# Two-layer graph network: masked multi-head attention, then gated graph attention

A Trainium2 kernel in raw Bass, and a series of changes to it. Each change is traced through the code, then its result is given.

The kernel takes 32 graphs of 256 nodes as 16 pairs, and each engine runs its own program in which one body serves up to four pairs at once: one whose input is prepared (`pn`), one in the first layer (`p0`), and two in parts of the second (`p1`, `p2`). A `Fori` loop covers the steady state, with unrolled bodies ahead of it and behind it. Weights and activations are split into a high part and a low remainder, and `chunk_product` forms three matmuls per 128-row chunk into one of eight PSUM banks. `Signal` semaphores, counted as `p * per + k`, order the engines; most fills of shared banks are counted on `use0` and `use1` from the table `USES`. Before the first pair, scalar and vector build the weight parts, and `consts.sem`, with three increments of 1, holds tensor and scalar back until the constants are written.

## The inputs

The reference program's inputs, by name, type and shape:

~~~text
x: float32 [32, 256, 384]
adj: bool [32, 256, 256]
L0_gnn_Wq: float32 [384, 384]
L0_gnn_bq: float32 [384]
L0_gnn_Wk: float32 [384, 384]
L0_gnn_bk: float32 [384]
L0_gnn_Wv: float32 [384, 384]
L0_gnn_bv: float32 [384]
L0_gnn_Wf: float32 [384, 384]
L0_gnn_bf: float32 [384]
L1_gnn_W: float32 [12, 384, 32]
L1_gnn_b: float32 [32]
L1_gnn_w_src: float32 [12, 32, 1]
L1_gnn_w_dst: float32 [12, 32, 1]
L1_gnn_H_w: float32 [384, 384]
L1_gnn_H_b: float32 [384]
~~~

## The kernel

This version passes the check below. Parts that the changes do not touch are left out, as marked.

~~~python
import concourse.bass as bass
from concourse import mybir
F32 = mybir.dt.float32
F32R = mybir.dt.float32r
BF16 = mybir.dt.bfloat16
U8 = mybir.dt.uint8
ALU = mybir.AluOpType
ACT = mybir.ActivationFunctionType
AX = mybir.AxisListType
P = 128
GRAPHS, NODES, H = 32, 256, 384
PAIRS = GRAPHS // 2
T = 2 * NODES // P
W = T * P
KC = H // P
NH, HD = 6, 64
AH, OD = 12, 32
E1 = OD + 1
UNITS = 2 * NH
SLOTS = 10
PROJECTIONS = [("Q", c) for c in range(KC)] + [("K", c) for c in range(KC)] + [("V", t) for t in range(T)]
STEPS = UNITS + 3
FIRST = 9
EARLY = 6
GATE = 3
FACTORS = (6, 7, 9, 11)
EPS = 1e-5
MASKED = -9000000000000000.0
LEAK = 0.2
SHIFT = 40.0
def unit(n):
    c, g, side = n // 4, (n // 2) % 2, n % 2
    return c, g, side, 2 * c + side
class Signal:
    def __init__(self, nc, name, per):
        self.sem, self.per = nc.alloc_semaphore(name), per
    def upto(self, p, k):
        return p * self.per + k
def due(p, k):
    return not isinstance(p, int) or p > 0 or (p == 0 and k > 0)
class Chain:
    def __init__(self, nc, name):
        self.sem, self.per, self.count = nc.alloc_semaphore(name), None, 0
    def start(self, p):
        if self.per is None and self.count:
            self.per = self.count
        assert isinstance(p, int) and p == 0 or self.per is not None
        self.count = 0
    def link(self, eng, ins, p):
        self.count += 1
        ins.then_inc(self.sem, 1)
        eng.wait_ge(self.sem, (0 if isinstance(p, int) and p == 0 else p * self.per) + self.count)
def _banks():
    layer0 = [("A", c) for c in range(KC)] + PROJECTIONS + [("E", c) for c in range(KC)]
# ... lines 55 to 77 left out
def graph_layers(nc, x, adj, adjT, Wq, Wk, Wv, Wf, W1, HwT, bq, bk, bv, bf, gb, w_src, w_dst, Hb, out):
# ... lines 79 to 82 left out
    def sb(name, shape, dt=F32):
        return nc.alloc_sbuf_tensor(name, shape, dt)
# ... lines 85 to 122 left out
    G = sb("G", [P, 2, 2, AH, E1])
# ... lines 124 to 127 left out
    X = sb("X", [P, T, 3, 2, AH, E1], BF16)
# ... lines 129 to 134 left out
    bank = [nc.alloc_psum_tensor(f"bank{b}", [P, 512], F32) for b in range(8)]
    ctx = bank[3]
    acc = [bank[6], bank[7]]
    def sig(name, per):
        return Signal(nc, name, per)
# ... lines 140 to 169 left out
    chain_a2, chain_d2 = Chain(nc, "chain_a2"), Chain(nc, "chain_d2")
    def bank_of(name, k):
        return bank[USES[name, k][0]]
    def filled(name, k):
        return USES[name, k][1] + 1
    def read(name, k):
        return {
            "A": (lo_done, k + 1), "Q": (q_done, k + 1), "K": (k_done, k + 1), "V": (v_done, k + 1),
            "S": (exp_done, 2 * k + 2), "PT": (pt_done, k + 1), "D": (y_done, k + 1),
            "E": (lo2_done, k + 1), "h": (h1_done, k + 1), "gate": (gl_done, k + 1), "sT": (sT_done, 1),
            "SR": (m_done, k + 1), "acc": (acc_out, 2 * T),
        }[name]
    def before(p, name, k):
        b, _, earlier = USES[name, k]
        if earlier[1:] == ("pair before",):
            what = ("acc", 0) if b in (6, 7) else earlier[0]
            return (*read(*what), p - 1)
        if earlier[0][0] == "E":
            return (*read(*earlier[1]), p) if isinstance(p, int) and p == 0 else (*read(*earlier[0]), p - 1)
        return (*read(*earlier[0]), p)
    def used_before(p, name, k):
        signal, count, pair = before(p, name, k)
        return due(pair, count)
    def reader_done(p, name, k):
        signal, count, pair = before(p, name, k)
        return signal.sem, signal.upto(pair, count)
    def seg(n):
        return slice(n * P, (n + 1) * P)
    def gat(n):
        return n // 6, 2 * (n % 6)
    waited = nc.alloc_semaphore("waited")
    def settle(eng):
        eng.sem_inc(waited, 1)
    def sync_body(sp, pn, p0, p1, p2):
# ... lines 204 to 214 left out
        if p2 is not None:
            for g in range(2):
                sp.wait_ge(out_done.sem, out_done.upto(p2, 2 * g + 2))
                settle(sp)
                sp.dma_start(out_v[p2, :, 2 * g:2 * g + 2, :],
                             hy[:, 2 * g:2 * g + 2, :]).then_inc(stored[g].sem, 16)
        if p0 is not None:
            if due(p0 - 1, 2):
# ... lines 223 to 227 left out
    def chunk_product(o, c, stat_hi, stat_lo, mov_hi, mov_lo):
        nc.tensor.matmul(o, stat_hi, mov_hi, start=c == 0, stop=False, skip_group_check=True)
        nc.tensor.matmul(o, stat_hi, mov_lo, start=False, stop=False, skip_group_check=True)
        return nc.tensor.matmul(o, stat_lo, mov_hi, start=False, stop=c == KC - 1, skip_group_check=True)
    def project_T(o, name, k, c):
        return chunk_product(o[:, :], c, w_hi[name][:, c, seg(k)], w_lo[name][:, c, seg(k)], hT_hi[:, c, :], hT_lo[:, c, :])
    def project(o, name, t, c):
        return chunk_product(o[:, 0:H], c, hT_hi[:, c, seg(t)], hT_lo[:, c, seg(t)], w_hi[name][:, c, :], w_lo[name][:, c, :])
    def tensor_body(pe, p0, p1, p2):
        def s_rows(n, p):
            g, head = gat(n)
            if used_before(p, "SR", n):
                pe.wait_ge(*reader_done(p, "SR", n))
            o = bank_of("SR", n)
            for k in range(2):
                last = nc.tensor.matmul(o[:, k * NODES:(k + 1) * NODES], sel[:, head + k, :],
                                        sT[:, g * NODES:(g + 1) * NODES], start=True, stop=True)
            last.then_inc(use1.sem, 1)
        def gather(n, p):
            g, head = gat(n)
            first = head - head % NH
            if n == 0:
                pe.wait_ge(adjT_done.sem, adjT_done.upto(p, 1))
                pe.wait_ge(gl_done.sem, gl_done.upto(p, T))
                pe.wait_ge(h1_done.sem, h1_done.upto(p, T))
            elif n % 3 == 0:
                pe.wait_ge(acc_out.sem, acc_out.upto(p, 2 * (n // 3)))
            if n % 6 == 0:
                pe.wait_ge(x2_done.sem, x2_done.upto(p, 2 * g + 2))
            if n % 3 == 0:
                for i in range(2):
                    for j in range(2):
                        for part in range(3):
                            nc.tensor.matmul(acc[i][:, NH * E1:2 * NH * E1], adj_p[:, 2 * g + j, seg(i)],
                                             X[:, 2 * g + j, part, 1, first:first + NH, :],
                                             start=j == 0 and part == 0, stop=False, skip_group_check=True)
            pe.wait_ge(m_done.sem, m_done.upto(p, n + 1))
            for k in range(2):
                col = (head + k) % NH
                for i in range(2):
                    o = acc[i][:, 0:2 * NH * E1].rearrange("p (r h e) -> p r h e", r=2, h=NH)[:, :, col, :]
                    for j in range(2):
                        for part in range(3):
                            last = nc.tensor.matmul(o, Mp[:, n % 2, k, j, seg(i)], X[:, 2 * g + j, part, :, head + k, :],
                                                    start=False, stop=False, skip_group_check=True)
            last.then_inc(mm_done.sem, 1)
        def scores(n):
            c, g, side, head = unit(n)
            rows = slice(side * HD, (side + 1) * HD)
            if used_before(p0, "S", n):
                pe.wait_ge(*reader_done(p0, "S", n))
            o = bank_of("S", n)
            if n == 0:
                pe.wait_ge(q_done.sem, q_done.upto(p0, KC))
                pe.wait_ge(k_done.sem, k_done.upto(p0, KC))
                pe.wait_ge(mask_done.sem, mask_done.upto(p0, 1))
            for q in range(2):
                t = 2 * g + q
                o_q = o[:, q * NODES:(q + 1) * NODES]
                nc.tensor.matmul(o_q, qT[rows, c, seg(t)], kT[rows, c, g * NODES:(g + 1) * NODES], start=True, stop=False)
                last = nc.tensor.matmul(o_q, ident_b[:, :], mask[:, t, :], start=False, stop=True)
            last.then_inc(use0.sem, 1)
        def probs_T(n):
            if used_before(p0, "PT", n):
                pe.wait_ge(*reader_done(p0, "PT", n))
            o = bank_of("PT", n)
            for q in range(2):
                pn = (pn0_done, pn1_done)[q]
                pe.wait_ge(pn.sem, pn.upto(p0, n + 1))
                for k in range(2):
                    last = nc.tensor.transpose(o[:, k * NODES + q * P:k * NODES + (q + 1) * P],
                                               probs[:, n % 4, q, seg(k)], ident[:, :])
            last.then_inc(use0.sem, 1)
        def context(n):
            c, g, side, head = unit(n)
            pe.wait_ge(pt_done.sem, pt_done.upto(p0, n + 1))
            if n == 0:
                pe.wait_ge(v_done.sem, v_done.upto(p0, T))
            if n == 0 and due(p0 - 1, KC):
                pe.wait_ge(clo_done.sem, clo_done.upto(p0 - 1, KC))
            if n % 4 == 0 and c > 0:
                pe.wait_ge(clo_done.sem, clo_done.upto(p0, c))
            for k in range(2):
                last = nc.tensor.matmul(ctx[side * HD:(side + 1) * HD, g * NODES:(g + 1) * NODES],
                                        v_sb[:, 2 * g + k, head * HD:(head + 1) * HD], probsT[:, n % 2, k, :],
                                        start=k == 0, stop=k == 1)
            last.then_inc(pv_done.sem, 1)
        if p2 is not None:
            s_rows(EARLY + 1, p2)
        if p0 is not None:
            for c in range(KC):
                if used_before(p0, "A", c):
                    pe.wait_ge(*reader_done(p0, "A", c))
                o = bank_of("A", c)
                for t in range(T):
                    if c == 0:
                        pe.wait_ge(ln1_done.sem, ln1_done.upto(p0, t + 1))
                    last = nc.tensor.transpose(o[:, seg(t)], hn[:, t, seg(c)], ident[:, :])
                last.then_inc(use0.sem, 1)
        if p2 is not None:
            gather(EARLY, p2)
        for slot in range(SLOTS):
            n = EARLY + 1 + slot
            if p2 is not None and n + 1 < UNITS:
                s_rows(n + 1, p2)
            if p0 is not None:
                what, k = PROJECTIONS[slot]
                if isinstance(p0, int) and p0 == 0:
                    pe.wait_ge(w_lo_done.sem, w_names.index("W" + what.lower()) + 1)
                if used_before(p0, what, k):
                    pe.wait_ge(*reader_done(p0, what, k))
                o = bank_of(what, k)
                for c in range(KC):
                    if slot == 0:
                        pe.wait_ge(hi_done.sem, hi_done.upto(p0, c + 1))
                        pe.wait_ge(lo_done.sem, lo_done.upto(p0, c + 1))
                    if what == "V":
                        last = project(o, "Wv", k, c)
                    else:
                        last = project_T(o, {"Q": "Wq", "K": "Wk"}[what], k, c)
                last.then_inc(use0.sem, 1)
            if p2 is not None and n < UNITS:
                gather(n, p2)
        if p1 is not None:
            for c in range(KC):
                if p0 is not None:
                    pe.wait_ge(*reader_done(p0, "E", c))
                o = bank_of("E", c)
                for t in range(T):
                    if c == 0:
                        pe.wait_ge(ln2_done.sem, ln2_done.upto(p1, t + 1))
                    last = nc.tensor.transpose(o[:, seg(t)], hn[:, t, seg(c)], ident[:, :])
                last.then_inc(e_filled.sem, 1)
        for s in range(STEPS):
            if p0 is not None and s < UNITS:
                scores(s)
            for what, name, t in (("h", "W1", s), ("gate", "Hw", s - GATE)):
                if p1 is not None and 0 <= t < T:
                    if used_before(p1, what, t):
                        pe.wait_ge(*reader_done(p1, what, t))
                    for c in range(KC):
                        if s == 0:
                            pe.wait_ge(hi2_done.sem, hi2_done.upto(p1, c + 1))
                            pe.wait_ge(lo2_done.sem, lo2_done.upto(p1, c + 1))
                        last = project(bank_of(what, t), name, t, c)
                    last.then_inc(use1.sem, 1)
            if p0 is not None and 0 <= s - 2 < UNITS:
                probs_T(s - 2)
            if p1 is not None and s == FIRST - 2:
                if used_before(p1, "sT", 0):
                    pe.wait_ge(*reader_done(p1, "sT", 0))
                pe.wait_ge(parts_done.sem, parts_done.upto(p1, 1))
                settle(pe)
                o_b = bank_of("sT", 0)[:, :].bitcast(BF16)
                for t in range(T):
                    last = nc.tensor.transpose(o_b[0:3 * AH, seg(t)], s_parts[:, t, :], ident_b[:, :])
                last.then_inc(use1.sem, 1)
            if p1 is not None and s == FIRST:
                pe.wait_ge(sT_done.sem, sT_done.upto(p1, 1))
            if p1 is not None and 0 <= s - FIRST < EARLY:
                s_rows(s - FIRST, p1)
            if p0 is not None and 0 <= s - 3 < UNITS:
                context(s - 3)
            if p1 is not None and 0 <= s - FIRST - 1 < EARLY - 1:
                gather(s - FIRST - 1, p1)
        def output(t, chunks):
            for c in chunks:
                last = project(bank_of("D", t), "Wf", t, c)
            return last
        if p1 is not None:
            s_rows(EARLY, p1)
        if p0 is not None:
            if isinstance(p0, int) and p0 == 0:
                pe.wait_ge(w_lo_done.sem, len(w_names))
            pe.wait_ge(chi_done.sem, chi_done.upto(p0, KC - 1))
            pe.wait_ge(clo_done.sem, clo_done.upto(p0, KC - 1))
            for t in range(3):
                if used_before(p0, "D", t):
                    pe.wait_ge(*reader_done(p0, "D", t))
                output(t, range(KC - 1))
        if p1 is not None:
            gather(EARLY - 1, p1)
        if p0 is not None:
            pe.wait_ge(chi_done.sem, chi_done.upto(p0, KC))
            pe.wait_ge(clo_done.sem, clo_done.upto(p0, KC))
            for t in range(3):
                output(t, [KC - 1]).then_inc(use0.sem, 1)
            for t in range(3, T):
                pe.wait_ge(*reader_done(p0, "D", t))
                output(t, range(KC)).then_inc(use0.sem, 1)
    def vector_body(dve, pn, p0, p1, p2):
        by_graph = "p (g c) h -> p g c h"
        s_of = sd[:, :, 0:AH]
        d_of = sd[:, :, AH:2 * AH]
        d4 = d_of.rearrange(by_graph, c=2)
        D4 = dmax[:, :].rearrange("p (g h) -> p g h", g=2).unsqueeze(2).broadcast_to([P, 2, 2, AH])
        if pn is not None:
            chain_d0.start(pn)
        if p1 is not None:
            chain_d1.start(p1)
        if p2 is not None:
            chain_d2.start(p2)
        def neighbours(n, p):
            g, head = gat(n)
# ... lines 432 to 434 left out
            elif due(p - 1, UNITS):
                dve.wait_ge(mm_done.sem, mm_done.upto(p - 1, UNITS))
            o = bank_of("SR", n)
            for k in range(2):
                for j in range(2):
                    t = 2 * g + j
                    last = nc.vector.scalar_tensor_tensor(
                        Mp[:, n % 2, k, j, :], o[:, k * NODES:(k + 1) * NODES], d_neg[:, t, head + k:head + k + 1],
                        adj_n[:, t, :], ALU.is_ge, ALU.mult)
            last.then_inc(m_done.sem, 1)
        def acc_leave(q, p):
# ... lines 446 to 452 left out
            for i in range(2):
                t = 2 * g + i
                left, right = acc[i][:, 0:NH * E1], acc[i][:, NH * E1:2 * NH * E1]
                nc.vector.tensor_tensor(part1[:, i, :, :], left.rearrange("p (h e) -> p h e", h=NH),
                                        a_neg[:, t, heads].unsqueeze(2).broadcast_to([P, NH, E1]), ALU.mult)
                nc.vector.tensor_tensor(part2[:, i, :, :], right.rearrange("p (h e) -> p h e", h=NH),
                                        e_out[:, t, 1, heads].unsqueeze(2).broadcast_to([P, NH, E1]),
                                        ALU.mult).then_inc(acc_out.sem, 1)
        def divide(q, p, chain):
            g, hf = q // 2, q % 2
            heads = slice(hf * NH, (hf + 1) * NH)
            for i in range(2):
                dve.wait_ge(num_done.sem, num_done.upto(p, 2 * q + i + 1))
                last = nc.vector.reciprocal(dinv[:, i, :], part1[:, i, :, OD])
            chain.link(dve, last, p)
            for i in range(2):
                nc.vector.tensor_tensor(h1[:, 2 * g + i, heads, :], part1[:, i, :, 0:OD],
                                        dinv[:, i, :].unsqueeze(2).broadcast_to([P, NH, OD]),
                                        ALU.mult).then_inc(f_done.sem, 1)
        def elu(t):
            dve.wait_ge(e1_done.sem, e1_done.upto(p2, t + 1))
            v = h1[:, t, :, :].rearrange("p h e -> p (h e)")
            nc.vector.scalar_tensor_tensor(v, e_sb[:, t % 2, :], -1.0, v, ALU.add, ALU.max).then_inc(elu_done.sem, 1)
        def mix(tiles):
            for t in tiles:
                dve.wait_ge(w1_done.sem, w1_done.upto(p2, t + 1))
                dve.wait_ge(gate_done.sem, gate_done.upto(p2, t + 1))
                v = h1[:, t, :, :].rearrange("p h e -> p (h e)")
                last = nc.vector.scalar_tensor_tensor(v, gl[:, t, :], 1.0, v, ALU.add, ALU.mult)
            chain_d2.link(dve, last, p2)
            for t in tiles:
                v = h1[:, t, :, :].rearrange("p h e -> p (h e)")
                nc.vector.scalar_tensor_tensor(hy[:, t, :], v, 0.5, hy[:, t, :], ALU.mult, ALU.add).then_inc(out_done.sem, 1)
        def context_low(c):
            dve.wait_ge(pv_done.sem, pv_done.upto(p0, 4 * c + 4))
            dve.wait_ge(chi_done.sem, chi_done.upto(p0, c + 1))
            nc.vector.scalar_tensor_tensor(cT_lo[:, c, :], ctx[:, :], bv_c[:, c:c + 1], cT_hi[:, c, :].bitcast(F32),
                                           ALU.add, ALU.subtract).then_inc(clo_done.sem, 1)
        if p0 is not None:
            for c in range(KC):
                dve.wait_ge(use0.sem, use0.upto(p0, filled("A", c)))
                o = bank_of("A", c)
                dve.wait_ge(hi_done.sem, hi_done.upto(p0, c + 1))
                nc.vector.scalar_tensor_tensor(hT_lo[:, c, :], o[:, :], 0.0, hT_hi[:, c, :].bitcast(F32),
                                               ALU.max, ALU.subtract).then_inc(lo_done.sem, 1)
        if p2 is not None:
            neighbours(EARLY + 1, p2)
        for slot in range(SLOTS + 1):
            if p2 is not None and slot in (2, 5):
                acc_leave(slot // 3 + 2, p2)
            if p2 is not None and EARLY + 2 + slot < UNITS:
                neighbours(EARLY + 2 + slot, p2)
            if p1 is not None and slot == 0:
                dve.wait_ge(y_done.sem, y_done.upto(p1, T))
# ... lines 507 to 518 left out
            if p1 is not None and slot == 3:
# ... lines 520 to 523 left out
                for t in range(T):
                    nc.vector.tensor_scalar(hn[:, t, :], y[:, t, :], mv2[:, t, 0:1], rstd2[:, t:t + 1],
                                            ALU.subtract, ALU.mult).then_inc(ln2_done.sem, 1)
            if p2 is not None and slot == 5:
                mix((0, 1))
        if p1 is not None:
            for c in range(KC):
                dve.wait_ge(e_filled.sem, e_filled.upto(p1, c + 1))
                o = bank_of("E", c)
                dve.wait_ge(hi2_done.sem, hi2_done.upto(p1, c + 1))
                nc.vector.scalar_tensor_tensor(hT_lo[:, c, :], o[:, :], 0.0, hT_hi[:, c, :].bitcast(F32),
# ... lines 535 to 537 left out
        for s in range(STEPS):
# ... lines 539 to 544 left out
            if p0 is not None and s < UNITS:
                dve.wait_ge(use0.sem, use0.upto(p0, filled("S", s)))
                o = bank_of("S", s)
                nc.vector.tensor_reduce(nmax[:, s % 4, :], o[:, :].rearrange("p (q k) -> p q k", q=2),
                                        AX.X, ALU.max, negate=True).then_inc(max_done.sem, 1)
            if p0 is not None and 0 <= s - 1 < UNITS:
                n = s - 1
                dve.wait_ge(rinv_done.sem, rinv_done.upto(p0, n + 1))
                nc.vector.tensor_scalar(probs[:, n % 4, 1, :], probs[:, n % 4, 1, :], rinv[:, n % 4, 1:2], None,
                                        ALU.mult).then_inc(pn1_done.sem, 1)
            if p1 is not None and s == FIRST + 4:
                dve.wait_ge(aneg_done.sem, aneg_done.upto(p1, 1))
                acc_leave(0, p1)
            if p1 is not None and 0 <= s - GATE < T:
                t = s - GATE
                dve.wait_ge(use1.sem, use1.upto(p1, filled("gate", t)))
                o = bank_of("gate", t)
                nc.vector.tensor_tensor(gl[:, t, :], o[:, 0:H], Hb_b[:, :], ALU.add).then_inc(gl_done.sem, 1)
            if p1 is not None and 0 <= s - 1 < T:
                t = s - 1
                dve.wait_ge(tw_done.sem, tw_done.upto(p1, t + 1))
                nc.vector.tensor_reduce(sd[:, t, :], tw[:, t % 2, :, :], AX.X, ALU.add).then_inc(sd_done.sem, 1)
            if pn is not None and s == 0:
                dve.wait_ge(x_in.sem, x_in.upto(pn, 16))
# ... lines 569 to 575 left out
            if p1 is not None and s == 2:
                dve.wait_ge(adjT_in.sem, adjT_in.upto(p1, 16))
                nc.vector.tensor_scalar(adj_n[:, :, :], adjT_u[:, :, :], -1.0, None, ALU.mult).then_inc(adjN_done.sem, 1)
            if pn is not None and s == 3:
                dve.wait_ge(stat_done.sem, stat_done.upto(pn, 1))
# ... lines 581 to 586 left out
                for t in range(T):
                    nc.vector.tensor_scalar(hn[:, t, :], x_sb[:, t, :], mv[:, t, 0:1], rstd[:, t:t + 1],
                                            ALU.subtract, ALU.mult).then_inc(ln1_done.sem, 1)
            if p1 is not None and s == 4:
                dve.wait_ge(sd_done.sem, sd_done.upto(p1, T))
# ... lines 592 to 597 left out
                nc.vector.tensor_tensor(sp3[:, :, 2, :], s_rest[:, :, :], sp3[:, :, 1, :], ALU.subtract).then_inc(parts_done.sem, 1)
                nc.vector.tensor_scalar(d_neg[:, :, :], d_of, -1.0, None, ALU.mult).then_inc(dneg_done.sem, 1)
            if p1 is not None and s == 5:
                dve.wait_ge(dmax_done.sem, dmax_done.upto(p1, 1))
# ... lines 602 to 608 left out
            if p1 is not None and s == 6:
                dve.wait_ge(e_done.sem, e_done.upto(p1, 2))
                nc.vector.tensor_scalar(a_neg[:, :, :], e_out[:, :, 0, :], -1.0, None, ALU.mult).then_inc(aneg_done.sem, 1)
            if p1 is not None and s in FACTORS:
                t = FACTORS.index(s)
# ... lines 614 to 637 left out
        for t in range(T):
            if p1 is not None and t == 3:
                neighbours(EARLY, p1)
            if p0 is not None:
# ... lines 642 to 645 left out
                if t == 0 and due(p0 - 1, T):
                    dve.wait_ge(hy_done.sem, hy_done.upto(p0 - 1, T))
                nc.vector.tensor_tensor(y[:, t, :], o[:, 0:H], xb[:, t, :], ALU.add).then_inc(y_done.sem, 1)
    def scalar_body(act, p0, p1, p2):
        flat = "p h e -> p (h e)"
# ... lines 651 to 653 left out
        def context_high(c):
            act.wait_ge(pv_done.sem, pv_done.upto(p0, 4 * c + 4))
            nc.scalar.activation(cT_hi[:, c, :], ctx[:, :], ACT.Identity, bias=bv_c[:, c:c + 1]).then_inc(chi_done.sem, 1)
# ... lines 657 to 661 left out
        for slot in range(SLOTS + 1):
            if p0 is not None and 0 <= slot - 1 < SLOTS:
                what, k = PROJECTIONS[slot - 1]
                act.wait_ge(use0.sem, use0.upto(p0, filled(what, k)))
                o = bank_of(what, k)
                if what == "Q":
# ... lines 668 to 690 left out
        for s in range(STEPS):
# ... lines 692 to 709 left out
            if p1 is not None and s < T:
# ... lines 711 to 717 left out
                if s == 0 and due(p1 - 1, T):
                    act.wait_ge(out_done.sem, out_done.upto(p1 - 1, T))
                nc.scalar.activation(h1[:, s, :, :].rearrange(flat), o[:, 0:H], ACT.Copy).then_inc(h1_done.sem, 1)
            if p0 is not None and 0 <= s - 2 < UNITS:
# ... lines 722 to 743 left out
            if p1 is not None and s == 5:
                act.wait_ge(ein_done.sem, ein_done.upto(p1, 1))
                nc.scalar.activation(e_out[:, :, 0:2, :], e_in[:, :, 0:2, :], ACT.Exp)
                nc.scalar.activation(e_out[:, :, 2, :], e_in[:, :, 2, :], ACT.Exp, bias=shift_c[:, :]).then_inc(e_done.sem, 1)
                nc.scalar.activation(e_leak[:, :, :], e_in[:, :, 2, :], ACT.Exp, scale=LEAK, bias=shift_c[:, :]).then_inc(e_done.sem, 1)
            if p1 is not None and s - 1 in FACTORS:
                t = FACTORS.index(s - 1)
# ... lines 751 to 765 left out
    def gpsimd_body(pool, pn, p0, p1, p2):
# ... lines 767 to 771 left out
        def sum_parts(q, p):
            for i in range(2):
                pool.wait_ge(acc_out.sem, acc_out.upto(p, 2 * q + i + 1))
                nc.gpsimd.tensor_tensor(part1[:, i, :, :].rearrange(flat), part1[:, i, :, :].rearrange(flat),
                                        part2[:, i, :, :].rearrange(flat), ALU.add).then_inc(num_done.sem, 1)
        def add_bias(g, p):
            for t in (2 * g, 2 * g + 1):
                pool.wait_ge(f_done.sem, f_done.upto(p, 4 * g + 2 + t % 2 + 1))
                nc.gpsimd.tensor_tensor(h1[:, t, :, :], h1[:, t, :, :],
                                        gb_b[:, :].unsqueeze(1).broadcast_to([P, AH, OD]), ALU.add).then_inc(v1_done.sem, 1)
        for slot in range(SLOTS + 1):
            if p2 is not None and slot in (2, 5):
# ... lines 784 to 786 left out
            if p0 is not None and slot == 0:
# ... lines 788 to 790 left out
                settle(pool)
                nc.gpsimd.tensor_scalar(mask[:, :, :], adj_u[:, :, :], -MASKED, MASKED, ALU.mult, ALU.add).then_inc(mask_done.sem, 1)
            if p1 is not None and slot == 1:
                pool.wait_ge(stat2_done.sem, stat2_done.upto(p1, 1))
# ... lines 795 to 809 left out
        for s in range(STEPS):
            if pn is not None and s == 1:
                pool.wait_ge(stat_done.sem, stat_done.upto(pn, 1))
                settle(pool)
                chain_p0.link(pool, nc.gpsimd.tensor_scalar(veps[:, :], mv[:, :, 1], EPS, None, ALU.add), pn)
                nc.gpsimd.tensor_tensor(rstd[:, :], veps[:, :], half[:, 0:T], ALU.pow).then_inc(rstd_done.sem, 1)
            if p1 is not None and s < T:
# ... lines 817 to 821 left out
                th_f = th[:, s % 2, :, :].rearrange(flat)
                nc.gpsimd.tensor_tensor(tw[:, s % 2, 0:AH, :].rearrange(flat), th_f, wsrc_b[:, :], ALU.mult)
                nc.gpsimd.tensor_tensor(tw[:, s % 2, AH:2 * AH, :].rearrange(flat), th_f,
                                        wdst_b[:, :], ALU.mult).then_inc(tw_done.sem, 1)
            if p1 is not None and s == 4:
                pool.wait_ge(dm_done.sem, dm_done.upto(p1, 1))
                settle(pool)
                nc.gpsimd.partition_all_reduce(dmax[:, :], dmax2[:, :], P, bass.bass_isa.ReduceOp.max).then_inc(dmax_done.sem, 1)
            if p1 is not None and s in FACTORS:
                t = FACTORS.index(s)
                pool.wait_ge(e_done.sem, e_done.upto(p1, 2))
                pool.wait_ge(h1_done.sem, h1_done.upto(p1, t + 1))
                if t >= 2:
                    pool.wait_ge(x2_done.sem, x2_done.upto(p1, t - 1))
                nc.gpsimd.tensor_tensor(G[:, t % 2, 1, :, 0:OD], h1[:, t, :, :],
                                        e_leak[:, t, :].unsqueeze(2).broadcast_to([P, AH, OD]), ALU.mult).then_inc(g2_done.sem, 1)
            if p1 is not None and s - 1 in FACTORS:
                t = FACTORS.index(s - 1)
                f3 = "p r h e -> p (r h e)"
                pool.wait_ge(x1_done.sem, x1_done.upto(p1, t + 1))
                nc.gpsimd.tensor_tensor(X[:, t, 2, :, :, :].rearrange(f3), G[:, t % 2, :, :, :].rearrange(f3),
                                        X[:, t, 1, :, :, :].rearrange(f3), ALU.subtract).then_inc(x2_done.sem, 1)
            if p1 is not None and s == FACTORS[-1] + 2:
# ... lines 845 to 848 left out
                for t in range(T):
                    nc.gpsimd.tensor_tensor(hy[:, t, :], hr[:, t, :], y[:, t, :], ALU.add).then_inc(hy_done.sem, 1)
            if p1 is not None and s == FIRST + 4:
                sum_parts(0, p1)
        if p1 is not None:
            sum_parts(1, p1)
    shift_c = sb("shift_c", [P, 1])
    block = nc.Block()
    with block:
        @block.sync
        def _(sp):
            sp.dma_start(x_sb[:, :, :], x_v[0, :, :, :]).then_inc(x_in.sem, 16)
            sp.dma_start(adj_u[:, :, :], adj_v[0, :, :, :]).then_inc(adj_in.sem, 16)
            sp.dma_start(stage[0], w_dram[0].rearrange("(c p) n -> p c n", p=P)).then_inc(w_in[0].sem, 16)
            for col, dst in ((bq, bq_c), (bk, bk_c), (bv, bv_c)):
                sp.dma_start(dst[:, :], col).then_inc(rows_in.sem, 16)
            for row, dst in ((bf, bf_b), (Hb, Hb_b), (w_src, wsrc_b), (w_dst, wdst_b), (gb, gb_b)):
                sp.dma_start(dst[:, :], row.partition_broadcast(P).rearrange("p a n -> p (a n)")).then_inc(rows_in.sem, 16)
            for n in range(1, len(w_names)):
                sp.dma_start(stage[n], w_dram[n].rearrange("(c p) n -> p c n", p=P)).then_inc(w_in[n].sem, 16)
            sync_body(sp, 1, 0, None, None)
            sync_body(sp, 2, 1, 0, None)
            sync_body(sp, 3, 2, 1, 0)
            with sp.Fori(3, PAIRS - 1) as i:
                sync_body(sp, i + 1, i, i - 1, i - 2)
            sync_body(sp, None, PAIRS - 1, PAIRS - 2, PAIRS - 3)
            sync_body(sp, None, None, PAIRS - 1, PAIRS - 2)
            sync_body(sp, None, None, None, PAIRS - 1)
            for g in range(2):
                sp.wait_ge(stored[g].sem, stored[g].upto(PAIRS, 0))
        @block.tensor
        def _(pe):
            pe.wait_ge(consts.sem, 3)
            tensor_body(pe, 0, None, None)
            tensor_body(pe, 1, 0, None)
            tensor_body(pe, 2, 1, 0)
            with pe.Fori(3, PAIRS) as i:
                tensor_body(pe, i, i - 1, i - 2)
            tensor_body(pe, None, PAIRS - 1, PAIRS - 2)
            tensor_body(pe, None, None, PAIRS - 1)
        @block.vector
        def _(dve):
            nc.vector.memset(shift_c[:, :], SHIFT).then_inc(consts.sem, 1)
            vector_body(dve, 0, None, None, None)
            for n, name in enumerate(w_names):
                dve.wait_ge(w_hi_done.sem, n + 1)
                nc.vector.tensor_tensor(w_lo[name][:, :, :], stage[n], w_hi[name][:, :, :].bitcast(F32),
                                        ALU.subtract).then_inc(w_lo_done.sem, 1)
            dve.wait_ge(rows_in.sem, 16 * 8)
            nc.vector.tensor_scalar(bq8_c[:, :], bq_c[:, :], float(HD) ** -0.5, None, ALU.mult).then_inc(consts.sem, 1)
            vector_body(dve, 1, 0, None, None)
            vector_body(dve, 2, 1, 0, None)
            vector_body(dve, 3, 2, 1, 0)
            with dve.Fori(3, PAIRS - 1) as i:
                vector_body(dve, i + 1, i, i - 1, i - 2)
            vector_body(dve, None, PAIRS - 1, PAIRS - 2, PAIRS - 3)
            vector_body(dve, None, None, PAIRS - 1, PAIRS - 2)
            vector_body(dve, None, None, None, PAIRS - 1)
        @block.scalar
        def _(act):
            for n, name in enumerate(w_names):
                act.wait_ge(w_in[n].sem, 16)
                nc.scalar.activation(w_hi[name][:, :, :], stage[n], ACT.Copy).then_inc(w_hi_done.sem, 1)
            act.wait_ge(rows_in.sem, 16 * 8)
            act.wait_ge(consts.sem, 3)
            scalar_body(act, 0, None, None)
            scalar_body(act, 1, 0, None)
            scalar_body(act, 2, 1, 0)
            with act.Fori(3, PAIRS) as i:
                scalar_body(act, i, i - 1, i - 2)
            scalar_body(act, None, PAIRS - 1, PAIRS - 2)
            scalar_body(act, None, None, PAIRS - 1)
        @block.gpsimd
        def _(pool):
            set_up = nc.alloc_semaphore("set_up")
            nc.gpsimd.memset(half[:, :], -0.5).then_inc(set_up, 1)
            nc.gpsimd.memset(ident[:, :], 0.0).then_inc(set_up, 1)
            nc.gpsimd.memset(sel[:, :, :], 0.0).then_inc(set_up, 1)
            nc.gpsimd.memset(sT[:, :], 0.0).then_inc(set_up, 1)
            pool.wait_ge(set_up, 4)
            nc.gpsimd.affine_select(out=ident[:, :], in_=ident[:, :], compare_op=ALU.not_equal, fill=1.0, base=0,
                                    pattern=[[-1, P]], channel_multiplier=1).then_inc(set_up, 1)
            pool.wait_ge(set_up, 5)
            nc.gpsimd.tensor_copy(ident_b[:, :], ident[:, :]).then_inc(set_up, 1)
            for j in range(3):
                nc.gpsimd.affine_select(out=sel[:, :, :], in_=sel[:, :, :], compare_op=ALU.not_equal, fill=1.0,
                                        base=-AH * j, pattern=[[-1, AH], [0, P]], channel_multiplier=1).then_inc(set_up, 1)
                pool.wait_ge(set_up, 7 + j)
            pool.wait_ge(rows_in.sem, 16 * 8)
            pool.nop().then_inc(consts.sem, 1)
            gpsimd_body(pool, 0, None, None, None)
            gpsimd_body(pool, 1, 0, None, None)
            gpsimd_body(pool, 2, 1, 0, None)
            gpsimd_body(pool, 3, 2, 1, 0)
            with pool.Fori(3, PAIRS - 1) as i:
                gpsimd_body(pool, i + 1, i, i - 1, i - 2)
            gpsimd_body(pool, None, PAIRS - 1, PAIRS - 2, PAIRS - 3)
            gpsimd_body(pool, None, None, PAIRS - 1, PAIRS - 2)
            gpsimd_body(pool, None, None, None, PAIRS - 1)
_INS = ["x", "adj", "adjT", "Wq", "Wk", "Wv", "Wf", "W1", "HwT", "bq", "bk", "bv", "bf", "gb", "w_src", "w_dst", "Hb"]
def kernel(**inputs):
    import numpy as np
    import concourse.bacc as bacc
    from concourse.bass_utils import run_bass_kernel_spmd
    a = {k: np.asarray(v) for k, v in inputs.items()}
    adj = a["adj"]
    laid = {
        "x": a["x"], "adj": adj, "adjT": adj.transpose(0, 2, 1),
        "Wq": a["L0_gnn_Wq"], "Wk": a["L0_gnn_Wk"], "Wv": a["L0_gnn_Wv"], "Wf": a["L0_gnn_Wf"],
        "W1": a["L1_gnn_W"].transpose(1, 0, 2).reshape(H, H), "HwT": a["L1_gnn_H_w"].T,
        "bq": a["L0_gnn_bq"].reshape(KC, P).T, "bk": a["L0_gnn_bk"].reshape(KC, P).T, "bv": a["L0_gnn_bv"].reshape(KC, P).T, "bf": a["L0_gnn_bf"][None],
        "gb": a["L1_gnn_b"][None], "w_src": a["L1_gnn_w_src"].reshape(1, H), "w_dst": a["L1_gnn_w_dst"].reshape(1, H),
# ... lines 961 to 964 left out
    for name in _INS:
        v = np.ascontiguousarray(laid[name])
        arrays[f"in_{name}"] = v
        args.append(nc.dram_tensor(f"in_{name}", v.shape, mybir.dt.from_np(v.dtype), kind="ExternalInput").ap())
    args.append(nc.dram_tensor("out", (GRAPHS, NODES, H), F32, kind="ExternalOutput").ap())
    graph_layers(nc, *args)
    r = run_bass_kernel_spmd(nc, [arrays], core_ids=[0])
    return r.results[0]["out"]
~~~

## The check

Each version is built for the chip and then run in the instruction-level simulator with its race detector on. The run must end, and the outputs must be finite and agree with the reference within bounds. A version can fail by a data race (a PSUM bank conflict among them), a semaphore race, a deadlock, NaN or inf, wrong values, a read of memory that it has not written, or a refusal by the build. The simulator fills memory that was never written with NaN and refuses most reads of bytes that still belong to an earlier tile.

## Change 1, to the kernel above

~~~diff
--- before.py
+++ after.py
@@ -332,8 +332,6 @@
                 s_rows(n + 1, p2)
             if p0 is not None:
                 what, k = PROJECTIONS[slot]
-                if isinstance(p0, int) and p0 == 0:
-                    pe.wait_ge(w_lo_done.sem, w_names.index("W" + what.lower()) + 1)
                 if used_before(p0, what, k):
                     pe.wait_ge(*reader_done(p0, what, k))
                 o = bank_of(what, k)
@@ -878,7 +876,8 @@
                 sp.wait_ge(stored[g].sem, stored[g].upto(PAIRS, 0))
         @block.tensor
         def _(pe):
-            pe.wait_ge(consts.sem, 3)
+            pe.wait_ge(consts.sem, 6)
+            pe.wait_ge(w_lo_done.sem, len(w_names))
             tensor_body(pe, 0, None, None)
             tensor_body(pe, 1, 0, None)
             tensor_body(pe, 2, 1, 0)
@@ -888,7 +887,8 @@
             tensor_body(pe, None, None, PAIRS - 1)
         @block.vector
         def _(dve):
-            nc.vector.memset(shift_c[:, :], SHIFT).then_inc(consts.sem, 1)
+            nc.vector.memset(shift_c[:, :], SHIFT).then_inc(consts.sem, 2)
+            dve.wait_ge(consts.sem, 2)
             vector_body(dve, 0, None, None, None)
             for n, name in enumerate(w_names):
                 dve.wait_ge(w_hi_done.sem, n + 1)
@@ -936,6 +936,7 @@
                 pool.wait_ge(set_up, 7 + j)
             pool.wait_ge(rows_in.sem, 16 * 8)
             pool.nop().then_inc(consts.sem, 1)
+            pool.nop().then_inc(consts.sem, 2)
             gpsimd_body(pool, 0, None, None, None)
             gpsimd_body(pool, 1, 0, None, None)
             gpsimd_body(pool, 2, 1, 0, None)
~~~

The change replaces the first pair's per-projection `w_lo_done` waits with one wait at the head of the tensor program, raises the increments on `consts.sem`, and has tensor wait for 6 there. Two things are to be checked: whether every `w_lo_done` increment can occur before `tensor_body` starts, and whether the scalar engine's wait for 3 on `consts.sem` is met only once `shift_c`, `bq8_c` and gpsimd's set-up are complete.

`w_lo_done` is incremented once per name in the vector loop over `w_names`, which waits for `w_hi_done`. Scalar writes each `w_hi` ahead of its own wait on `consts.sem`, and the body in front of the loop takes only the `pn` branches. The full count can be reached while tensor stands at its head.

`consts.sem` receives 2 from the `shift_c` memset, 1 from `bq8_c`, and 1 and 2 from gpsimd's nops. Scalar still waits for 3. The memset and first nop give 2 + 1 = 3 without `bq8_c`; the nops alone give 1 + 2 = 3 without `shift_c`. That threshold no longer means completion.

The new `dve.wait_ge(consts.sem, 2)` has the same defect, and it is met first: it stands at the head of vector's program, while scalar first copies every weight. The memset's 2 satisfies it. The nops wait for `set_up` and `rows_in`, neither fed by vector, so both can land beforehand and satisfy it with 3. Two unordered sources that can each meet one wait are a semaphore race.

Verdict: it fails with a semaphore race.

Result: the version failed with a semaphore race.

~~~text
SemaphoreRace: Pool (I-6943) increments semaphore 109:consts from 3 to 5 and is not ordered after DVE (I-3779)'s wait for it >= 2, which can be met by DVE (I-3777) (incremented it to 2) and also by this update: on hardware the wait may pass after either.
~~~

## Change 2, to the kernel above

~~~diff
--- before.py
+++ after.py
@@ -332,8 +332,6 @@
                 s_rows(n + 1, p2)
             if p0 is not None:
                 what, k = PROJECTIONS[slot]
-                if isinstance(p0, int) and p0 == 0:
-                    pe.wait_ge(w_lo_done.sem, w_names.index("W" + what.lower()) + 1)
                 if used_before(p0, what, k):
                     pe.wait_ge(*reader_done(p0, what, k))
                 o = bank_of(what, k)
~~~

The change removes the first pair's wait on `w_lo_done` ahead of each Q, K and V projection in `tensor_body`. Two things are to be checked: whether the slot-0 waits on `lo_done` place every vector write of `w_lo` before the projections that read it, and whether the scalar engine's writes of `w_hi` are ordered before those projections through `w_hi_done` and the vector program.

Vector writes every `w_lo[name]` in its loop over `w_names`, then forms `bq8_c`, and only then enters `vector_body(dve, 1, 0, None, None)`, its first body with `p0` = 0. There the writes of `hT_lo` carry `.then_inc(lo_done.sem, 1)`. Tensor's slot 0 waits for `lo_done` 1, 2 and 3 ahead of its three chunks, and slots 1 to 9 follow in tensor's program. The Trainium skill's page "PSUM — Partial Sum Buffer" states that the Vector and Scalar queues are strict FIFO and that an attached increment fires on completion. The first `lo_done` increment therefore lies behind all `w_lo` writes, with the `bq8_c` operation between.

Scalar writes each `w_hi[name]` with `.then_inc(w_hi_done.sem, 1)`. Vector waits for `n + 1` before it reads that `w_hi`, so its loop ends only after the last copy. The order runs from `w_hi` through `w_hi_done`, the loop and `lo_done` to the projection. Both parts of `Wq`, `Wk` and `Wv` are complete when a product reads them.

Verdict: it passes the check.

Result: the version passed the check.

## Change 3, on top of change 2

~~~diff
--- before.py
+++ after.py
@@ -395,8 +395,6 @@
         if p1 is not None:
             s_rows(EARLY, p1)
         if p0 is not None:
-            if isinstance(p0, int) and p0 == 0:
-                pe.wait_ge(w_lo_done.sem, len(w_names))
             pe.wait_ge(chi_done.sem, chi_done.upto(p0, KC - 1))
             pe.wait_ge(clo_done.sem, clo_done.upto(p0, KC - 1))
             for t in range(3):
@@ -876,7 +874,8 @@
                 sp.wait_ge(stored[g].sem, stored[g].upto(PAIRS, 0))
         @block.tensor
         def _(pe):
-            pe.wait_ge(consts.sem, 3)
+            pe.wait_ge(consts.sem, 6)
+            pe.wait_ge(w_lo_done.sem, len(w_names))
             tensor_body(pe, 0, None, None)
             tensor_body(pe, 1, 0, None)
             tensor_body(pe, 2, 1, 0)
@@ -886,7 +885,8 @@
             tensor_body(pe, None, None, PAIRS - 1)
         @block.vector
         def _(dve):
-            nc.vector.memset(shift_c[:, :], SHIFT).then_inc(consts.sem, 1)
+            nc.vector.memset(shift_c[:, :], SHIFT).then_inc(consts.sem, 2)
+            dve.wait_ge(consts.sem, 2)
             vector_body(dve, 0, None, None, None)
             for n, name in enumerate(w_names):
                 dve.wait_ge(w_hi_done.sem, n + 1)
@@ -908,7 +908,7 @@
                 act.wait_ge(w_in[n].sem, 16)
                 nc.scalar.activation(w_hi[name][:, :, :], stage[n], ACT.Copy).then_inc(w_hi_done.sem, 1)
             act.wait_ge(rows_in.sem, 16 * 8)
-            act.wait_ge(consts.sem, 3)
+            act.wait_ge(consts.sem, 6)
             scalar_body(act, 0, None, None)
             scalar_body(act, 1, 0, None)
             scalar_body(act, 2, 1, 0)
@@ -934,6 +934,7 @@
                 pool.wait_ge(set_up, 7 + j)
             pool.wait_ge(rows_in.sem, 16 * 8)
             pool.nop().then_inc(consts.sem, 1)
+            pool.nop().then_inc(consts.sem, 2)
             gpsimd_body(pool, 0, None, None, None)
             gpsimd_body(pool, 1, 0, None, None)
             gpsimd_body(pool, 2, 1, 0, None)
~~~

The change moves the remaining `w_lo_done` wait to the head of the tensor program, raises the increments on `consts.sem`, and has tensor and scalar wait there for 6. Two things are to be checked: whether the `consts.sem` increments sum to 6 only once all set-up is complete, and whether those increments and all of `w_lo_done` can occur without the bodies that wait for them.

Four updates feed `consts.sem`: 2 from the `shift_c` memset, 1 from `bq8_c`, and 1 and 2 from gpsimd's nops behind its set-up. They sum to 6, so the waits for 6 in tensor and scalar need every one. That place holds.

Scalar's `w_hi` copies stand ahead of `act.wait_ge(consts.sem, 6)`. The vector loop waits for `w_hi_done` and posts `w_lo_done`; `bq8_c` waits for `rows_in`, which DMA fills. The vector body ahead of the loop has only `pn` = 0. No tensor or scalar body is needed for these increments.

What decides is `dve.wait_ge(consts.sem, 2)`. The memset's 2 meets it. The nops wait only for `set_up`, gpsimd's own, and `rows_in`, so nothing holds them until vector has passed. Together they bring 1 + 2 = 3 and meet the wait with the memset uncounted, which is a semaphore race. The printed readers of `shift_c`, scalar's `Exp` activations, sit behind 6, so a chip would not be harmed there; the simulator's rule is broken.

Verdict: it fails with a semaphore race.

Result: the version failed with a semaphore race.

~~~text
SemaphoreRace: Pool (I-6942) increments semaphore 109:consts from 3 to 5 and is not ordered after DVE (I-3778)'s wait for it >= 2, which can be met by DVE (I-3776) (incremented it to 2) and also by this update: on hardware the wait may pass after either.
~~~

## Change 4, to the kernel above

~~~diff
--- before.py
+++ after.py
@@ -397,8 +397,6 @@
         if p1 is not None:
             s_rows(EARLY, p1)
         if p0 is not None:
-            if isinstance(p0, int) and p0 == 0:
-                pe.wait_ge(w_lo_done.sem, len(w_names))
             pe.wait_ge(chi_done.sem, chi_done.upto(p0, KC - 1))
             pe.wait_ge(clo_done.sem, clo_done.upto(p0, KC - 1))
             for t in range(3):
@@ -878,7 +876,8 @@
                 sp.wait_ge(stored[g].sem, stored[g].upto(PAIRS, 0))
         @block.tensor
         def _(pe):
-            pe.wait_ge(consts.sem, 3)
+            pe.wait_ge(consts.sem, 6)
+            pe.wait_ge(w_lo_done.sem, len(w_names))
             tensor_body(pe, 0, None, None)
             tensor_body(pe, 1, 0, None)
             tensor_body(pe, 2, 1, 0)
@@ -888,7 +887,8 @@
             tensor_body(pe, None, None, PAIRS - 1)
         @block.vector
         def _(dve):
-            nc.vector.memset(shift_c[:, :], SHIFT).then_inc(consts.sem, 1)
+            nc.vector.memset(shift_c[:, :], SHIFT).then_inc(consts.sem, 2)
+            dve.wait_ge(consts.sem, 2)
             vector_body(dve, 0, None, None, None)
             for n, name in enumerate(w_names):
                 dve.wait_ge(w_hi_done.sem, n + 1)
@@ -910,7 +910,7 @@
                 act.wait_ge(w_in[n].sem, 16)
                 nc.scalar.activation(w_hi[name][:, :, :], stage[n], ACT.Copy).then_inc(w_hi_done.sem, 1)
             act.wait_ge(rows_in.sem, 16 * 8)
-            act.wait_ge(consts.sem, 3)
+            act.wait_ge(consts.sem, 6)
             scalar_body(act, 0, None, None)
             scalar_body(act, 1, 0, None)
             scalar_body(act, 2, 1, 0)
@@ -936,6 +936,7 @@
                 pool.wait_ge(set_up, 7 + j)
             pool.wait_ge(rows_in.sem, 16 * 8)
             pool.nop().then_inc(consts.sem, 1)
+            pool.nop().then_inc(consts.sem, 2)
             gpsimd_body(pool, 0, None, None, None)
             gpsimd_body(pool, 1, 0, None, None)
             gpsimd_body(pool, 2, 1, 0, None)
~~~

The change moves the `w_lo_done` wait before the `Wf` products to the head of the tensor program, keeping the per-projection waits, and raises the `consts.sem` increments and the tensor and scalar thresholds. Two things are to be checked: whether all `w_lo_done` increments can occur before any `tensor_body` work, and whether `consts.sem` reaches 6 exactly when the vector and gpsimd constants are all written.

Each pass of the vector loop over `w_names` waits for `w_hi_done` and posts one `w_lo_done`. The `w_hi` copies stand in scalar's program before `act.wait_ge(consts.sem, 6)`, and sync's DMAs bring the weights. Tensor's head wait can therefore be met with no `tensor_body` begun, and the kept waits per projection find their counts already there.

The memset of `shift_c` adds 2 to `consts.sem`, `bq8_c` adds 1, and the nops add 1 and 2. The total is 6, so tensor and scalar pass only with all constants written.

The wait added for vector is the third place. `dve.wait_ge(consts.sem, 2)` follows the memset and takes its 2 as the sign that it is done. gpsimd reaches its nops through `set_up` and `rows_in`, and vector increments neither. The nops can add 1 + 2 = 3 first, which is enough for that wait without the memset. The second nop is unordered against the wait and can satisfy it: a semaphore race. Scalar's printed reads of `shift_c` remain behind 6, so for these reads only the simulator's rule is broken.

Verdict: it fails with a semaphore race.

Result: the version failed with a semaphore race.

~~~text
SemaphoreRace: Pool (I-6952) increments semaphore 109:consts from 3 to 5 and is not ordered after DVE (I-3788)'s wait for it >= 2, which can be met by DVE (I-3786) (incremented it to 2) and also by this update: on hardware the wait may pass after either.
~~~

## Change 5, to the kernel above

~~~diff
--- before.py
+++ after.py
@@ -397,8 +397,6 @@
         if p1 is not None:
             s_rows(EARLY, p1)
         if p0 is not None:
-            if isinstance(p0, int) and p0 == 0:
-                pe.wait_ge(w_lo_done.sem, len(w_names))
             pe.wait_ge(chi_done.sem, chi_done.upto(p0, KC - 1))
             pe.wait_ge(clo_done.sem, clo_done.upto(p0, KC - 1))
             for t in range(3):
~~~

The change removes the first pair's wait for all of `w_lo_done` ahead of the `Wf` products in `tensor_body`. Two things are to be checked: whether the vector increments awaited earlier, on `lo_done` and `clo_done`, follow the write of `w_lo` for `Wf`, and whether the later `W1` and `Hw` products, which have no `w_lo_done` wait of their own, are ordered after their weights.

For `p0` = 0 the `Wf` products stand behind `pe.wait_ge(clo_done.sem, clo_done.upto(p0, KC - 1))`, a wait for 2. `context_low` posts that count in `vector_body(dve, 1, 0, None, None)`, as the same body posts `lo_done`. In vector's program that body follows the loop that writes every `w_lo[name]`, and the `bq8_c` operation as well. Vector's queue is strict FIFO. The loop waits for `w_hi_done` at `n + 1` before each read of `w_hi`, so both parts of `Wf` are complete.

The `W1` and `Hw` products belong to `p1`, first in `tensor_body(pe, 1, 0, None)`, behind all of `tensor_body(pe, 0, None, None)`. Tensor's program also opens with `pe.wait_ge(consts.sem, 3)`. The memset, `bq8_c` and the nop add 1 each, so 3 needs the `bq8_c` increment, which stands behind the whole loop. Every weight part precedes these products.

Verdict: it passes the check.

Result: the version passed the check.

## Change 6, on top of change 5

~~~diff
--- before.py
+++ after.py
@@ -361,19 +361,19 @@
         for s in range(STEPS):
             if p0 is not None and s < UNITS:
                 scores(s)
-            for what, name, t in (("h", "W1", s), ("gate", "Hw", s - GATE)):
-                if p1 is not None and 0 <= t < T:
-                    if used_before(p1, what, t):
-                        pe.wait_ge(*reader_done(p1, what, t))
+            if p1 is not None and s < T:
+                for what, name in (("h", "W1"), ("gate", "Hw")):
+                    if used_before(p1, what, s):
+                        pe.wait_ge(*reader_done(p1, what, s))
                     for c in range(KC):
-                        if s == 0:
+                        if s == 0 and what == "h":
                             pe.wait_ge(hi2_done.sem, hi2_done.upto(p1, c + 1))
                             pe.wait_ge(lo2_done.sem, lo2_done.upto(p1, c + 1))
-                        last = project(bank_of(what, t), name, t, c)
+                        last = project(bank_of(what, s), name, s, c)
                     last.then_inc(use1.sem, 1)
             if p0 is not None and 0 <= s - 2 < UNITS:
                 probs_T(s - 2)
-            if p1 is not None and s == FIRST - 2:
+            if p1 is not None and s == FIRST - 1:
                 if used_before(p1, "sT", 0):
                     pe.wait_ge(*reader_done(p1, "sT", 0))
                 pe.wait_ge(parts_done.sem, parts_done.upto(p1, 1))
@@ -384,28 +384,23 @@
                 last.then_inc(use1.sem, 1)
             if p1 is not None and s == FIRST:
                 pe.wait_ge(sT_done.sem, sT_done.upto(p1, 1))
-            if p1 is not None and 0 <= s - FIRST < EARLY:
+            if p1 is not None and 0 <= s - FIRST <= EARLY:
                 s_rows(s - FIRST, p1)
             if p0 is not None and 0 <= s - 3 < UNITS:
                 context(s - 3)
-            if p1 is not None and 0 <= s - FIRST - 1 < EARLY - 1:
+            if p1 is not None and 0 <= s - FIRST - 1 < EARLY:
                 gather(s - FIRST - 1, p1)
-        def output(t, chunks):
-            for c in chunks:
-                last = project(bank_of("D", t), "Wf", t, c)
-            return last
-        if p1 is not None:
-            s_rows(EARLY, p1)
         if p0 is not None:
+            def output(t, chunks):
+                for c in chunks:
+                    last = project(bank_of("D", t), "Wf", t, c)
+                return last
             pe.wait_ge(chi_done.sem, chi_done.upto(p0, KC - 1))
             pe.wait_ge(clo_done.sem, clo_done.upto(p0, KC - 1))
             for t in range(3):
                 if used_before(p0, "D", t):
                     pe.wait_ge(*reader_done(p0, "D", t))
                 output(t, range(KC - 1))
-        if p1 is not None:
-            gather(EARLY - 1, p1)
-        if p0 is not None:
             pe.wait_ge(chi_done.sem, chi_done.upto(p0, KC))
             pe.wait_ge(clo_done.sem, clo_done.upto(p0, KC))
             for t in range(3):
@@ -480,7 +475,7 @@
             chain_d2.link(dve, last, p2)
             for t in tiles:
                 v = h1[:, t, :, :].rearrange("p h e -> p (h e)")
-                nc.vector.scalar_tensor_tensor(hy[:, t, :], v, 0.5, hy[:, t, :], ALU.mult, ALU.add).then_inc(out_done.sem, 1)
+                nc.vector.scalar_tensor_tensor(v, v, 0.5, hy[:, t, :], ALU.mult, ALU.add).then_inc(out_done.sem, 1)
         def context_low(c):
             dve.wait_ge(pv_done.sem, pv_done.upto(p0, 4 * c + 4))
             dve.wait_ge(chi_done.sem, chi_done.upto(p0, c + 1))
~~~

The change issues each gate product beside its `h` product, moves the `sT` transposes one step later, drops the last `s_rows` and `gather` behind the step loop and widens the loop's conditions for them, and makes `mix` write `h1`. Two things are to be checked: whether `tensor_body` issues every `s_rows` and `gather`, with `use1` fills in the order `USES` counts, and whether the `hy` that `sync_body` stores holds the finished output.

`STEPS` is 15, so `s` ends at 14. With `FIRST` = 9 the loop issues `s_rows` 0 to 5 and `gather` 0 to 4; `s_rows(6, p1)` and `gather(5, p1)`, formerly behind the loop, are lost. The fill order breaks sooner. In the version it starts from, `use1` counts h(0), h(1), h(2), h(3), gate(0), and `USES`, from which `filled` reads, is unchanged: h(1) is fill 2. Now tensor issues h(0), gate(0), h(1). For pair 0 the count reaches 2 on gate(0), ahead of the nine matmuls of h(1).

Scalar's step 1, released at 2, reads h(1)'s bank while tensor writes it. The Trainium skill's page "PSUM — Partial Sum Buffer" states that a TensorE write and a ScalarE read on one bank and quadrant collide.

`sync_body` stores `hy`, but `mix` now writes `v`, a view of `h1`, so `hy` keeps gpsimd's `hr` plus `y` without the halved term. That fault and the lost steps lie behind step 1 of the first pair, where the bank conflict comes first.

Verdict: it fails with a data race.

Result: the version failed with a data race.

~~~text
PsumBankConflict: PSUM bank conflict (core 0): Activation READ(bank5) and the earlier PE WRITE(bank5) both use PSUM bank 5, partitions 0-31, and nothing orders them: the earlier instruction is PE instruction #407 and engine Activation is only synchronized with PE instructions through #398. Two engines may not access one 2048-byte PSUM bank within the same 32-partition quadrant at the same time, reads included and whether or not their bytes overlap (here partitions 0-127 on PE and 0-127 on Activation): the bank is one single-ported RAM per partition and the hardware does not arbitrate. On trn2 the NEFF runs to completion and NRT reports TRAINIUM_NC_ERROR_TYPE_PSUM_COLLISION (NRT_EXEC_COMPLETED_WITH_ERR, code 1004), a colliding read can return corrupted data and a colliding Activation or DVE write is mostly dropped; measured for every pairing of a PE write, an Activation read or write and a DVE read or write in one block, clean across quadrants and across banks. Order the two with a semaphore wait, or put them on different banks. (neuron-cc's scheduler fences such pairs, in a pass concourse does not run; Tile serializes the accesses to each PSUM bank.)
[cut]
~~~
